# A change to a kernel

A Trainium2 kernel in raw Bass. Each change is traced through the code before it is run; then its result is given, and at the end why.

## The inputs

The reference program's inputs, by name, type and shape:

~~~text
x: float32 [4, 128, 128, 128]
L0_conv_ln0_g: float32 [128]
L0_conv_ln0_b: float32 [128]
L0_conv_ln1_g: float32 [128]
L0_conv_ln1_b: float32 [128]
L0_conv_ln2_g: float32 [128]
L0_conv_ln2_b: float32 [128]
L0_conv_W_out: float32 [128, 128]
L0_conv_W_whiten: float32 [128, 128]
L0_conv_W_key: float32 [512, 128]
L0_conv_W_recep: float32 [128, 128]
L0_conv_W_value: float32 [128, 512]
L0_ffn_W: float32 [128, 128]
L0_ffn_V: float32 [128, 128]
L0_ffn_gamma: float32 [128]
L0_ffn_beta: float32 [128]
~~~

## The kernel

This version passes the check below. Parts that the changes do not touch are left out, as marked.

~~~python
import concourse.bass as bass
from concourse import mybir
from contextlib import ExitStack
def metaformer_kernel(nc, x, ln0_g, ln0_b, ln1_g, ln1_b, ln2_g, ln2_b,
                      W_out, W_whiten, W_key, W_recep, W_value,
                      W_ffn, V_ffn, bn_gamma, bn_beta, out):
    f32, f32r, i32 = mybir.dt.float32, mybir.dt.float32r, mybir.dt.int32
    ALU, ACT, AX = mybir.AluOpType, mybir.ActivationFunctionType, mybir.AxisListType
    B, C, H, Wd = x.shape
    T = H * Wd
    N = 512
    NT = B * T // N
    TPB = T // N
    HB = W_key.shape[0] // C
    L = 16
    CPT = N // L
    NC = T // L
    BLK = N // C
    WARM = 14
    TOL = 2.0 ** -21
    G = 4
    GC = NC // G
    GT = TPB // G
    SPLIT = 1
    STAGE = 2
    STAGES = TPB // STAGE
    RING = 10
    EARLY = 8
    LN_EPS = 1e-5
    KAPPA = (1.0 + LN_EPS) ** -0.5
    EPS0 = LN_EPS * 1e-6 / (1.0 + LN_EPS)
    x_d = x.rearrange("b c h w -> b c (h w)")
    out_d = out.rearrange("b c h w -> b c (h w)")
    xp_d = nc.dram_tensor("x_prime", (C, NT * N), f32, kind="Internal").ap()
    wx_d = nc.dram_tensor("w_x", (C, NT * N), f32, kind="Internal").ap()
    ctx = ExitStack()
    with ctx:
        def sb(name, cols, dt=f32, rows=C):
            return ctx.enter_context(nc.sbuf_tensor(name, [rows, cols], dt))
        def sem(name):
            return ctx.enter_context(nc.semaphore(name))
        def sems(name, n):
            return [sem(f"{name}{i}") for i in range(n)]
# ... lines 44 to 53 left out
        rec_hi, rec_lo = sb("rec_hi", C, f32r), sb("rec_lo", C, f32r)
        wf_T = sb("wf_T", C)
        value_hi, value_lo = sb("value_hi", SPLIT * C, f32r), sb("value_lo", SPLIT * C, f32r)
        value_T = sb("value_T", (HB - SPLIT) * C)
# ... lines 58 to 65 left out
        def tile(n=1):
            at = arena_at[0]
            arena_at[0] += n
            return [arena[:, (at + k) * N:(at + k + 1) * N] for k in range(n)]
        x_in = tile(4)
        (xn,), (xg,), (u,) = (tile() for _ in range(3))
        t0, t1 = tile(2), tile(2)
        (sg,), (y1,), (gate,), (y2,) = (tile() for _ in range(4))
        xt = tile(4)
        relu = tile(HB)
        hid = tile(HB)
        recep = tile(2)
        (rkv,) = tile()
        xp = tile(2)
        (wn,) = tile()
        wx = tile(2)
        assert arena_at[0] <= TPB + (RING - EARLY) * STAGE
        last_xp, last_y = wx_buf[(B - 2) % 2], wx_buf[(B - 1) % 2]
        LNS = ("0", "1", "2", "e")
# ... lines 85 to 87 left out
        rs = {k: sb(f"rs{k}", BLK) for k in LNS}
        shift0 = sb("shift0", BLK)
        bn_parts = sb("bn_parts", NT * 6)
        bn_mv = sb("bn_mv", 2)
        bn_small = sb("bn_small", 3)
        bn_scale = sb("bn_scale", 1)
        bn_bias = sb("bn_bias", 1)
        zero_warm_y = [sb(f"warm_y{k}", 1 + NC) for k in range(2)]
        warm_y, first_y = [z[:, 1:1 + NC] for z in zero_warm_y], [z[:, 0:NC] for z in zero_warm_y]
        pre = sb("pre", NC)
        diff = ln0_rows
        agree = sb("agree", B)
        agree_all = sb("agree_all", 1)
        agree_f = sb("agree_f", 1, rows=1)
        agree_i = sb("agree_i", 1, i32, rows=1)
        banks = [ctx.enter_context(nc.psum_tensor(f"bank{k}", [C, N], f32)) for k in range(8)]
        p_x, p_u, p_xp, p_wx, p_ha, p_hb, p_y2, p_kv = banks
        p_hid = (p_hb, p_ha, p_y2, p_hb)
        rows_in, weights_in, pool_prep, dve_prep, pe_prep = (sem(n) for n in ("rows_in", "weights_in", "pool_prep", "dve_prep", "pe_prep"))
        x_loaded = sems("x_loaded", 4)
        xp_stored = sems("xp_stored", 2)
        wx_stored = sems("wx_stored", 2)
        var_ok = {k: sem(f"var{k}_ok") for k in LNS}
        mv_part = {k: sem(f"mv{k}_part") for k in LNS}
        aggr_turn = sem("aggr_turn")
        shift0_ok, u_ok, y2_ok, wn_ok, y2_lo_ok, rkv_ok, t1_ok, xt_ok, bn_ok = (
            sem(n) for n in ("shift0_ok", "u_ok", "y2_ok", "wn_ok", "y2_lo_ok", "rkv_ok", "t1_ok", "xt_ok", "bn_ok"))
        rs_ok = {k: sem(f"rs{k}_ok") for k in LNS}
        hid_lo_ok = sems("hid_lo_ok", SPLIT)
        xg_ok, t0_ok, gate_ok, xp_ok = (sem(n) for n in ("xg_ok", "t0_ok", "gate_ok", "xp_ok"))
        hid_hi_ok, hid_ok, sg_ok, y1_ok, xn_ok, y2_hi_ok, recep_ok, relu_ok, wx_ok = (
            sem(n) for n in ("hid_hi_ok", "hid_ok", "sg_ok", "y1_ok", "xn_ok", "y2_hi_ok", "recep_ok", "relu_ok", "wx_ok"))
        x_tr, t1_tr, xp_tr, u_tr, y2_tr, wn_tr = (
            sem(n) for n in ("x_tr", "t1_tr", "xp_tr", "u_tr", "y2_tr", "wn_tr"))
        att_mm, rec_mm, hid_mm, kva_mm, kv_mm, wx_mm = (
            sem(n) for n in ("att_mm", "rec_mm", "hid_mm", "kva_mm", "kv_mm", "wx_mm"))
        bn_dve, bn_pool, bn_ready = sem("bn_dve"), sem("bn_pool"), sem("bn_ready")
        wx_back = sems("wx_back", 2)
# ... lines 126 to 134 left out
        PREP_DMAS = 6 + 7
        LAG = 7
        FIRST = LAG + 3
        LOOP_END = (NT - FIRST) // 8 * 8
        def phase1(eng, step):
            for i in range(1, FIRST):
                step(0, i)
            with eng.Fori(0, LOOP_END - 7, 8) as base:
                for m in range(FIRST, FIRST + 8):
                    step(base, m)
            for i in range(FIRST + LOOP_END, NT + LAG):
                step(0, i)
        def live(base, n):
            return not isinstance(base, int) or 0 <= base + n < NT
        def wait(eng, s, count):
            if not isinstance(count, int) or count > 0:
                eng.wait_ge(s, count)
        def ring(base, m, size, each=16):
            return base * (each // size) + each * (m // size + 1)
        seq_wx = wx_even[:, 0:B * N].rearrange("c (b n) -> c b n", b=B)
# ... lines 155 to 157 left out
        def blocks(ap):
            return ap.rearrange("p (j c) -> p j c", c=C)
        def by_block(buf):
            return buf[:, :].rearrange("p (j k) -> p j k", j=BLK)
        def per_token(ap):
            return ap.unsqueeze(2).to_broadcast([C, BLK, C])
        def by_step(buf):
            return buf.rearrange("p (t s c) -> p t s c", s=L, c=CPT)
        def group_of(buf, g, s):
            return by_step(buf)[:, g * GT:(g + 1) * GT, bass.ds(s, 1), :].rearrange("p t s c -> p (t s) c")
        def wx_in(b):
            return 16 * ((TPB, 1)[b % 2] + STAGES * (b // 2))
        def stage(k):
            at = TPB + (k + RING - EARLY) % RING * STAGE
            return arena[:, at * N:(at + STAGE) * N]
        def by_dve(t):
            return t % 4 != 3
        def add_last(eng, t, done):
            at = last_xp[:, t * N:(t + 1) * N].rearrange("p (c s) -> p c s", s=L)
            eng.tensor_tensor(at, at, last_y[:, t * N:(t + 1) * N].rearrange("p (s c) -> p c s", c=CPT), ALU.add)\
               .then_inc(done, 1)
        def hidden_rest(eng, j, base, n):
            wait(eng, hid_ok, 4 * (base + n) + j + 1)
            wait(eng, hid_hi_ok, SPLIT * (base + n) + j + 1)
            wait(eng, kva_mm, base + n)
            eng.tensor_tensor(hid_lo[j], hid[j], hid_hi[j].bitcast(f32), ALU.subtract).then_inc(hid_lo_ok[j], 1)
        def cols(ap):
            return ap.rearrange("p (t c) -> p t c", c=CPT)
        block = ctx.enter_context(nc.Block())
        @block.sync
        def _(sp):
            SW = STAGE * N
            def stage_load(k):
                if k >= RING:
                    sp.wait_ge(stage_out[k % RING], 16 * (k // RING))
                sp.dma_start(stage(k), xp_d[:, k * SW:(k + 1) * SW]).then_inc(stage_in[k % RING], 16)
            def load_and_store(b, base, m):
                if live(base, m - 4):
                    wait(sp, xt_ok, base + m - 3)
                if live(base, m):
                    col = (base + m - b * TPB) * N
                    sp.dma_start(x_in[m % 4], x_d[b, :, bass.ds(col, N)]).then_inc(x_loaded[m % 4], 16)
                if live(base, m - 6):
                    wait(sp, xp_ok, base + m - 5)
                    sp.dma_start(xp_d[:, bass.ds((base + m - 6) * N, N)], xp[m % 2]).then_inc(xp_stored[m % 2], 16)
                if live(base, m - 8):
                    wait(sp, wx_ok, base + m - 7)
# ... lines 205 to 217 left out
            for b in range(B):
                if b == 3:
                    for s in xp_stored:
                        sp.wait_ge(s, 16 * TPB // 2)
                    for k in range(EARLY):
# ... lines 223 to 232 left out
            for m in range(NT, NT + 8):
                load_and_store(B - 1, 0, m)
            for s in xp_stored + wx_stored:
                sp.wait_ge(s, 16 * NT // 2)
            sp.wait_ge(bn_ok, NT)
# ... lines 238 to 240 left out
            for b in range(B - 1):
                for j in range(STAGES):
# ... lines 243 to 248 left out
                    if b + 2 < B:
                        sp.dma_start(free, wx_d[:, (b + 2) * T + at:(b + 2) * T + at + SW]).then_inc(wx_back[b % 2], 16)
                    else:
                        sp.dma_start(free, xp_d[:, (b + 1) * T + at:(b + 1) * T + at + SW]).then_inc(last_xp_in, 16)
                    if j >= 2 and j - 2 + RING < STAGES:
# ... lines 254 to 283 left out
        def _(pe):
            def turn(bank, tile):
                for j in range(BLK):
                    mm = pe.transpose(bank[:, j * C:(j + 1) * C], tile[:, j * C:(j + 1) * C], ident[:, :])
                return mm
            def mm3(bank, hi, lo, m_hi, m_lo, start=True, stop=True):
                pe.matmul(bank, lo, m_hi, start=start, stop=False)
                pe.matmul(bank, hi, m_lo, start=False, stop=False)
                return pe.matmul(bank, hi, m_hi, start=False, stop=stop)
            def mm_tokens(bank, tile, weights):
                for j in range(BLK):
                    mm = pe.matmul(bank[:, j * C:(j + 1) * C], tile[:, j * C:(j + 1) * C], weights,
                                   start=True, stop=True)
                return mm
            def step(base, m):
                n0, n1, n2, n3, n4, n5, n6 = (m - k for k in range(7))
                def hidden(j):
                    mm3(p_hid[j][:, :], key_hi[:, j * C:(j + 1) * C], key_lo[:, j * C:(j + 1) * C],
                        y2_hi[:, :], y2_lo[:, :]).then_inc(hid_mm, 1)
                def value(second):
                    for j in range(2 * second, 2 * second + 2):
                        if j < SPLIT:
                            wait(pe, hid_lo_ok[j], base + n4 + 1)
                            mm = mm3(p_kv[:, :], value_hi[:, j * C:(j + 1) * C], value_lo[:, j * C:(j + 1) * C],
                                     hid_hi[j], hid_lo[j], start=(j == 0), stop=False)
                        else:
                            wait(pe, hid_ok, 4 * (base + n4) + j + 1)
                            mm = pe.matmul(p_kv[:, :], value_T[:, (j - SPLIT) * C:(j - SPLIT + 1) * C], hid[j],
                                           start=(j == 0), stop=(j == HB - 1))
                    mm.then_inc(kv_mm if second else kva_mm, 1)
                if live(base, n0):
                    wait(pe, x_loaded[n0 % 4], ring(base, n0, 4))
                    wait(pe, xn_ok, base + n0)
                    turn(p_x, x_in[n0 % 4]).then_inc(x_tr, 1)
                if live(base, n3):
                    wait(pe, y2_ok, base + n3 + 1)
                    wait(pe, relu_ok, 4 * (base + n3) - 1)
                    turn(p_y2, y2).then_inc(y2_tr, 1)
                if live(base, n2):
                    wait(pe, gate_ok, base + n2 + 1)
                    if not live(base, n1):
                        wait(pe, t1_ok, base + n2)
                    mm_tokens(p_u, gate, out_T).then_inc(att_mm, 1)
                if live(base, n4):
                    wait(pe, rkv_ok, base + n4)
                    value(0)
                if live(base, n5):
                    wait(pe, xp_ok, base + n5 + 1)
                    if live(base, n5 - 2):
                        wait(pe, wx_ok, base + n5 - 1)
                    else:
                        wait(pe, mv_part["e"], 2 * (base + n5) - 1)
                    turn(p_xp, xp[n5 % 2]).then_inc(xp_tr, 1)
                if live(base, n4):
                    value(1)
                if live(base, n3):
                    wait(pe, y2_hi_ok, base + n3 + 1)
                    wait(pe, y2_lo_ok, base + n3 + 1)
                    mm3(p_ha[:, :], rec_hi[:, :], rec_lo[:, :], y2_hi[:, :], y2_lo[:, :]).then_inc(rec_mm, 1)
                    wait(pe, relu_ok, 4 * (base + n3))
                    hidden(0)
                if live(base, n1):
                    wait(pe, u_ok, base + n1 + 1)
                    wait(pe, t1_ok, base + n1)
                    turn(p_u, u).then_inc(u_tr, 1)
                if live(base, n2):
                    wait(pe, t1_ok, base + n2 + 1)
                    if live(base, n6):
                        wait(pe, wn_ok, base + n6 + 1)
                    else:
                        wait(pe, xt_ok, base + n2)
                    turn(p_wx, t1[n2 % 2]).then_inc(t1_tr, 1)
                if live(base, n3):
                    wait(pe, recep_ok, base + n3 + 1)
                    hidden(1)
                    hidden(2)
                if live(base, n6):
                    wait(pe, wn_ok, base + n6 + 1)
                    if live(base, n5):
                        wait(pe, mv_part["e"], 2 * (base + n5) + 1)
                    else:
                        wait(pe, wx_ok, base + n6)
                    turn(p_xp, wn).then_inc(wn_tr, 1)
                if live(base, n3):
                    wait(pe, relu_ok, 4 * (base + n3) + 1)
                    hidden(3)
                if live(base, n5):
                    if live(base, n2):
                        wait(pe, xt_ok, base + n2 + 1)
                    mm_tokens(p_wx, xp[n5 % 2], wf_T[:, :]).then_inc(wx_mm, 1)
            pe.wait_ge(pool_prep, 5)
            step(0, 0)
            pe.wait_ge(weights_in, 16 * PREP_DMAS)
            pe.wait_ge(xn_ok, 1)
            for j in range(HB):
                pe.transpose(p_x[:, j * C:(j + 1) * C], hid[0][:, j * C:(j + 1) * C], ident[:, :])
                pe.transpose(p_y2[:, j * C:(j + 1) * C], hid[1][:, j * C:(j + 1) * C], ident[:, :])
                mm = pe.transpose(p_xp[:, j * C:(j + 1) * C], hid[2][:, j * C:(j + 1) * C], ident[:, :])
            mm.then_inc(pe_prep, 1)
            pe.wait_ge(dve_prep, 7)
            pe.matmul(p_u[:, 0:C], center[:, :], ffn_T, start=True, stop=True)
            pe.matmul(p_ha[:, :], hid[3][:, 0:C], sg, start=True, stop=True)
            pe.matmul(p_hb[:, 0:C], hid[3][:, 0:C], rec_T, start=True, stop=True).then_inc(pe_prep, 1)
            pe.wait_ge(dve_prep, 12)
            for j in range(HB):
                pe.matmul(p_kv[:, j:j + 1], y1[:, j * C:(j + 1) * C], b2, start=True, stop=True)
            pe.matmul(p_kv[:, HB:HB + 1], gate[:, 0:C], b2, start=True, stop=True)
            pe.matmul(p_x[:, :], center[:, :], y2, start=True, stop=True)
            pe.matmul(p_y2[:, 0:C], center[:, :], u[:, 0:C], start=True, stop=True).then_inc(pe_prep, 1)
            pe.wait_ge(dve_prep, 17)
            phase1(pe, step)
            def v_y(g, y):
                pe.matmul(banks[g][:, 0:GC], V_T, y, start=True, stop=True).then_inc(z_mm[g], 1)
# ... lines 397 to 424 left out
        def _(dve):
            def sums(k, tile, base, n):
                wait(dve, mv_part[k], 2 * (base + n))
                for j in range(BLK):
                    s_ = dve.bn_stats(st[k][:, 6 * j:6 * j + 6], tile[:, j * C:(j + 1) * C])
                s_.then_inc(mv_part[k], 1)
            def mean_var(k, base, n):
                wait(dve, mv_part[k], 2 * (base + n) + 1)
                wait(dve, var_ok[k], base + n)
                dve.sem_inc(aggr_turn, 1)
                for j in range(BLK):
                    s_ = dve.bn_aggr(mv[k][:, 2 * j:2 * j + 2], st[k][:, 6 * j:6 * j + 6])
                s_.then_inc(mv_part[k], 1)
            def add_eps(k, eps, base, n):
                wait(dve, mv_part[k], 2 * (base + n) + 2)
                wait(dve, rs_ok[k], base + n)
                dve.tensor_scalar(veps[k][:, :], by_block(mv[k])[:, :, 1], eps, None, ALU.add).then_inc(var_ok[k], 1)
            def scale_tokens(dst, k, src):
                return dve.tensor_tensor(blocks(dst), blocks(src), per_token(rs[k][:, :]), ALU.mult)
            def step(base, m):
                n0, n1, n2, n3, n4, n5, n6, n7 = (m - k for k in range(8))
                if live(base, n0):
                    wait(dve, x_tr, base + n0 + 1)
                    sums("0", p_x, base, n0)
                    wait(dve, shift0_ok, base + n0)
                    mean_var("0", base, n0)
                    add_eps("0", EPS0, base, n0)
                if live(base, n2):
                    wait(dve, att_mm, base + n2 + 1)
                    wait(dve, t1_tr, base + n2 - 1)
                    wait(dve, y2_ok, base + n2 - 1)
                    dve.tensor_tensor(t1[n2 % 2], p_u[:, :], t0[n2 % 2], ALU.add).then_inc(t1_ok, 1)
                if live(base, n6):
                    wait(dve, rs_ok["e"], base + n6 + 1)
                    wait(dve, wx_mm, base + n6 + 1)
                    wait(dve, wn_tr, base + n6)
                    scale_tokens(wn, "e", p_wx[:, :]).then_inc(wn_ok, 1)
                if live(base, n0):
                    wait(dve, rs_ok["0"], base + n0 + 1)
                    wait(dve, xn_ok, base + n0)
                    dve.scalar_tensor_tensor(out=shift0[:, :], in0=by_block(mv["0"])[:, :, 0], scalar=-1.0,
                                             in1=rs["0"][:, :], op0=ALU.mult, op1=ALU.mult).then_inc(shift0_ok, 1)
                if live(base, n2):
                    wait(dve, t1_ok, base + n2 + 1)
                    sums("2", t1[n2 % 2], base, n2)
                if live(base, n3):
                    wait(dve, y2_hi_ok, base + n3 + 1)
                    wait(dve, hid_mm, 4 * (base + n3))
                    dve.tensor_tensor(y2_lo[:, :], p_y2[:, :], y2_hi[:, :].bitcast(f32), ALU.subtract)\
                       .then_inc(y2_lo_ok, 1)
                if live(base, n2):
                    mean_var("2", base, n2)
                if live(base, n1):
                    wait(dve, rs_ok["1"], base + n1 + 1)
                    wait(dve, u_tr, base + n1)
                    for j in range(BLK):
                        s_ = dve.tensor_scalar(u[:, j * C:(j + 1) * C], t0[n1 % 2][:, j * C:(j + 1) * C],
                                               mv["1"][:, 2 * j:2 * j + 1], rs["1"][:, j:j + 1],
                                               ALU.subtract, ALU.mult)
                    s_.then_inc(u_ok, 1)
                if live(base, n5):
                    wait(dve, xp_tr, base + n5 + 1)
                    sums("e", p_xp, base, n5)
                if live(base, n4):
                    wait(dve, kv_mm, base + n4 + 1)
                    wait(dve, recep_ok, base + n4 + 1)
                    wait(dve, xp_ok, base + n4)
                    dve.tensor_tensor(rkv, p_kv[:, :], recep[n4 % 2], ALU.mult).then_inc(rkv_ok, 1)
                if live(base, n2):
                    add_eps("2", LN_EPS, base, n2)
                if live(base, n5):
                    mean_var("e", base, n5)
                if live(base, n2):
                    wait(dve, t1_tr, base + n2 + 1)
                    wait(dve, xp_ok, base + n2 - 3)
                    dve.scalar_tensor_tensor(out=xt[n2 % 4], in0=p_wx[:, :], scalar=2.0, in1=x_in[n2 % 4],
                                             op0=ALU.mult, op1=ALU.add).then_inc(xt_ok, 1)
                if live(base, n0):
                    wait(dve, t0_ok, base + n0 + 1)
                    sums("1", t0[n0 % 2], base, n0)
                if live(base, n7):
                    wait(dve, wx_ok, base + n7 + 1)
                    dve.bn_stats(bn_parts[:, bass.ds((base + n7) * 6, 6)], wx[n7 % 2]).then_inc(bn_ok, 1)
                if live(base, n5):
                    add_eps("e", LN_EPS, base, n5)
                if live(base, n2):
                    wait(dve, rs_ok["2"], base + n2 + 1)
                    wait(dve, y2_tr, base + n2)
                    scale_tokens(y2, "2", t1[n2 % 2]).then_inc(y2_ok, 1)
                if live(base, n0):
                    wait(dve, u_ok, base + n0)
                    mean_var("1", base, n0)
                    add_eps("1", LN_EPS, base, n0)
            dve.wait_ge(pool_prep, 5)
            dve.tensor_scalar(center[:, :], ident[:, :], -1.0 / C, None, ALU.add).then_inc(dve_prep, 1)
            dve.wait_ge(rows_in, 32)
            dve.tensor_scalar(g0_row, g0_row, KAPPA, None, ALU.mult).then_inc(dve_prep, 1)
            step(0, 0)
            dve.wait_ge(weights_in, 16 * PREP_DMAS)
            dve.wait_ge(pe_prep, 1)
            dve.tensor_copy(sg, p_x[:, :]).then_inc(dve_prep, 1)
            dve.tensor_scalar(value_T[:, :], p_y2[:, SPLIT * C:], 2.0, None, ALU.mult).then_inc(dve_prep, 1)
            dve.tensor_scalar(value_hi[:, :], p_y2[:, 0:SPLIT * C], 2.0, None, ALU.mult).then_inc(dve_prep, 1)
            dve.tensor_copy(small_T[:, :], p_xp[:, :]).then_inc(dve_prep, 1)
            dve.wait_ge(dve_prep, 5)
            dve.scalar_tensor_tensor(out=value_lo[:, :], in0=p_y2[:, 0:SPLIT * C], scalar=2.0,
                                     in1=value_hi[:, :].bitcast(f32), op0=ALU.mult, op1=ALU.subtract)\
               .then_inc(dve_prep, 1)
            dve.wait_ge(pe_prep, 2)
            dve.tensor_copy(wf_T[:, :], p_u[:, 0:C]).then_inc(dve_prep, 1)
            dve.tensor_copy(y1, p_ha[:, :]).then_inc(dve_prep, 1)
            dve.tensor_copy(gate[:, 0:C], p_hb[:, 0:C]).then_inc(dve_prep, 1)
            dve.tensor_scalar(y2, p_ha[:, :], g2, None, ALU.mult).then_inc(dve_prep, 1)
            dve.tensor_scalar(u[:, 0:C], p_hb[:, 0:C], g2, None, ALU.mult).then_inc(dve_prep, 1)
            dve.wait_ge(pe_prep, 3)
            dve.tensor_copy(hid_bias[:, :], p_kv[:, 0:HB + 1]).then_inc(dve_prep, 1)
            dve.tensor_copy(key_hi[:, :], p_x[:, :]).then_inc(dve_prep, 1)
            dve.tensor_copy(rec_hi[:, :], p_y2[:, 0:C]).then_inc(dve_prep, 1)
            dve.wait_ge(dve_prep, 15)
            dve.tensor_tensor(key_lo[:, :], p_x[:, :], key_hi[:, :].bitcast(f32), ALU.subtract).then_inc(dve_prep, 1)
            dve.tensor_tensor(rec_lo[:, :], p_y2[:, 0:C], rec_hi[:, :].bitcast(f32), ALU.subtract).then_inc(dve_prep, 1)
            phase1(dve, step)
            dve.wait_ge(bn_ok, NT)
            dve.bn_aggr(bn_mv[:, :], bn_parts[:, :]).then_inc(bn_dve, 1)
            dve.wait_ge(bn_dve, 1)
            dve.tensor_scalar(bn_small[:, 0:1], bn_mv[:, 1:2], LN_EPS, None, ALU.add).then_inc(bn_dve, 1)
            dve.wait_ge(bn_pool, 1)
            dve.tensor_tensor(bn_scale[:, :], gamma, bn_small[:, 1:2], ALU.mult).then_inc(bn_dve, 1)
            dve.wait_ge(bn_dve, 3)
            dve.tensor_tensor(bn_small[:, 2:3], bn_mv[:, 0:1], bn_scale[:, :], ALU.mult).then_inc(bn_dve, 1)
            dve.wait_ge(bn_dve, 4)
            dve.tensor_tensor(bn_bias[:, :], beta, bn_small[:, 2:3], ALU.subtract).then_inc(bn_ready, 1)
            def all_agree(b):
                dve.wait_ge(checked, b + 1)
                dve.tensor_reduce(agree[:, b:b + 1], diff[:, :], AX.X, ALU.min).then_inc(agreed, 1)
            for b in range(B):
                buf = wx_buf[b % 2]
                done = b * (WARM - 1 + L)
                def argument(g, s, count):
                    dve.wait_ge(z_mm[g], count)
                    dve.scalar_tensor_tensor(out=cols(pre[:, g * GC:(g + 1) * GC]), in0=group_of(buf, g, s),
                                             scalar=bn_scale[:, 0:1], in1=cols(banks[g][:, 0:GC]),
                                             op0=ALU.mult, op1=ALU.add).then_inc(pre_ok[g], 1)
                dve.wait_ge(bn_ready, 1)
                dve.wait_ge(wx_back[b % 2], wx_in(b))
# ... lines 570 to 595 left out
            with dve.If_eq(ok, 0):
                dve.memset(seq_y_buf, 0.0).then_inc(seq_zero, 1)
                with dve.Fori(0, TPB) as t:
                    with dve.Fori(0, CPT) as c:
                        with dve.Fori(0, L) as s:
# ... lines 601 to 603 left out
                            dve.scalar_tensor_tensor(out=seq_pre_buf, in0=seq_wx[:, :, bass.ds(s * CPT + c, 1)]
                                                     .rearrange("p b o -> p (b o)"),
                                                     scalar=bn_scale[:, 0:1], in1=banks[3][:, 0:B],
                                                     op0=ALU.mult, op1=ALU.add).then_inc(seq_pre, 1)
                            dve.wait_ge(seq_y, k + 1)
                            at = seq_xp[:, :, bass.ds(c * L + s, 1)].rearrange("p b o -> p (b o)")
                            dve.tensor_tensor(at, at, seq_y_buf, ALU.add).then_inc(seq_add, 1)
            with dve.Else():
                dve.nop()
        @block.scalar
        def _(act):
            for k, v in enumerate((ln1_g, ln1_b, ln2_g, ln2_b, bn_gamma, bn_beta)):
                act.dma_start(vecs[:, k:k + 1], v.rearrange("(c o) -> c o", o=1)).then_inc(weights_in, 16)
            def step(base, m):
                n0, n1, _, n3, _, _, n6 = (m - k for k in range(7))
                def relus(blocks_):
                    for j in blocks_:
                        wait(act, hid_mm, 4 * (base + n3) + j + 1)
                        wait(act, hid_ok, 4 * (base + n3) - 3 + j)
                        if j < SPLIT:
                            wait(act, hid_hi_ok, SPLIT * (base + n3) - SPLIT + j + 1)
                        act.activation(relu[j], p_hid[j][:, :], ACT.Relu,
                                       bias=hid_bias[:, j:j + 1]).then_inc(relu_ok, 1)
                def squares(blocks_):
                    for j in blocks_:
                        wait(act, relu_ok, 4 * (base + n3) + j + 1)
                        if j < SPLIT:
                            wait(act, kva_mm, base + n3)
                            act.activation(hid_hi[j], relu[j], ACT.Square).then_inc(hid_hi_ok, 1)
                            wait(act, hid_lo_ok[j], base + n3)
                        else:
                            wait(act, kva_mm if j < 2 else kv_mm, base + n3)
                        act.activation(hid[j], relu[j], ACT.Square).then_inc(hid_ok, 1)
                if live(base, n3):
                    wait(act, y2_tr, base + n3 + 1)
                    wait(act, hid_mm, 4 * (base + n3))
                    act.activation(y2_hi[:, :], p_y2[:, :], ACT.Copy).then_inc(y2_hi_ok, 1)
                if live(base, n0):
                    wait(act, shift0_ok, base + n0 + 1)
                    wait(act, xg_ok, base + n0)
                    for j in range(BLK):
                        s_ = act.activation(xn[:, j * C:(j + 1) * C], p_x[:, j * C:(j + 1) * C], ACT.Identity,
                                            bias=shift0[:, j:j + 1], scale=rs["0"][:, j:j + 1])
                    s_.then_inc(xn_ok, 1)
                if live(base, n3):
                    wait(act, rec_mm, base + n3 + 1)
                    wait(act, rkv_ok, base + n3 - 1)
                    act.activation(recep[n3 % 2], p_ha[:, :], ACT.Sigmoid, bias=hid_bias[:, HB:HB + 1])\
                       .then_inc(recep_ok, 1)
                    relus((0,))
                if live(base, n1):
                    wait(act, u_tr, base + n1 + 1)
                    wait(act, gate_ok, base + n1)
                    act.activation(sg, p_u[:, :], ACT.Sigmoid, bias=b1, scale=g1).then_inc(sg_ok, 1)
                    act.activation(y1, p_u[:, :], ACT.Identity, bias=b1, scale=g1).then_inc(y1_ok, 1)
                if live(base, n3):
                    squares((0,))
                    relus((1,))
                    squares((1,))
                    relus((2,))
                if live(base, n6):
                    wait(act, wn_tr, base + n6 + 1)
                    wait(act, wx_stored[n6 % 2], ring(base, n6 - 2, 2))
                    wait(act, bn_ok, base + n6 - 1)
                    act.activation(wx[n6 % 2].rearrange("p (s c) -> p c s", c=CPT),
                                   p_xp[:, :].rearrange("p (c s) -> p c s", s=L), ACT.Copy).then_inc(wx_ok, 1)
                if live(base, n3):
                    relus((3,))
                    squares((2, 3))
            step(0, 0)
            act.wait_ge(dve_prep, 17)
            phase1(act, step)
            act.wait_ge(bn_ready, 1)
            for b in range(B):
                buf = wx_buf[b % 2]
                done = b * (WARM - 1 + L)
                def state(g, dst, count):
                    act.wait_ge(pre_ok[g], count)
                    act.activation(dst, cols(pre[:, g * GC:(g + 1) * GC]), ACT.Sigmoid, bias=bn_bias[:, 0:1])\
                       .then_inc(y_ok[g], 1)
                act.wait_ge(wx_back[b % 2], wx_in(b))
                if b > 1:
                    act.wait_ge(checked, b - 1)
                for g in range(G):
                    act.activation(cols(warm_y[b % 2][:, g * GC:(g + 1) * GC]), group_of(buf, g, L - WARM), ACT.Sigmoid,
                                   bias=bn_bias[:, 0:1], scale=bn_scale[:, 0:1]).then_inc(y_ok[g], 1)
# ... lines 690 to 707 left out
        def _(pool):
            pool.memset(ident[:, :], 0.0).then_inc(pool_prep, 1)
            pool.memset(neg_half[:, :], -0.5).then_inc(pool_prep, 1)
            for z in zero_warm_y:
                pool.memset(z[:, 0:1], 0.0).then_inc(pool_prep, 1)
            pool.wait_ge(pool_prep, 4)
            pool.affine_select(out=ident[:, :], in_=ident[:, :], compare_op=ALU.not_equal, fill=1.0,
                               base=0, pattern=[[-1, C]], channel_multiplier=1).then_inc(pool_prep, 1)
            def inv_root(k, readers, base, n):
                wait(pool, var_ok[k], base + n + 1)
                for s_ in readers:
                    wait(pool, s_, base + n)
                pool.tensor_tensor(rs[k][:, :], veps[k][:, :], neg_half[:, :], ALU.pow).then_inc(rs_ok[k], 1)
            def step(base, m):
                n0, n1, n2, n3, n4, n5 = (m - k for k in range(6))
                if live(base, n0):
                    inv_root("0", (xn_ok,), base, n0)
                if live(base, n1):
                    inv_root("1", (u_ok,), base, n1)
                if live(base, n0):
                    wait(pool, xn_ok, base + n0 + 1)
                    wait(pool, t0_ok, base + n0)
                    pool.tensor_tensor(xg, xn, g0_row, ALU.mult).then_inc(xg_ok, 1)
                    wait(pool, xg_ok, base + n0 + 1)
                    wait(pool, t1_ok, base + n0 - 1)
                    wait(pool, u_ok, base + n0 - 1)
                    pool.tensor_tensor(t0[n0 % 2], xg, b0_row, ALU.add).then_inc(t0_ok, 1)
                if live(base, n4):
                    wait(pool, rkv_ok, base + n4 + 1)
                    wait(pool, xt_ok, base + n4 + 1)
                    wait(pool, xp_stored[n4 % 2], ring(base, n4 - 2, 2))
                    wait(pool, wx_mm, base + n4 - 1)
                    pool.tensor_tensor(xp[n4 % 2], rkv, xt[n4 % 4], ALU.add).then_inc(xp_ok, 1)
                if live(base, n2):
                    inv_root("2", (y2_ok,), base, n2)
                if live(base, n1):
                    wait(pool, sg_ok, base + n1 + 1)
                    wait(pool, y1_ok, base + n1 + 1)
                    wait(pool, att_mm, base + n1)
                    pool.tensor_tensor(gate, y1, sg, ALU.mult).then_inc(gate_ok, 1)
                if live(base, n3):
                    hidden_rest(pool, 0, base, n3)
                if live(base, n5):
                    inv_root("e", (wn_ok,), base, n5)
            pool.wait_ge(dve_prep, 2)
            step(0, 0)
            pool.wait_ge(dve_prep, 17)
            phase1(pool, step)
            pool.wait_ge(bn_dve, 2)
            pool.tensor_tensor(bn_small[:, 1:2], bn_small[:, 0:1], neg_half[:, 0:1], ALU.pow).then_inc(bn_pool, 1)
            def compare(b):
                if b:
                    pool.wait_ge(agreed, b)
                pool.tensor_tensor(cols(diff[:, :]), by_step(wx_buf[b % 2])[:, :, L - 1, :], cols(warm_y[b % 2]),
                                   ALU.subtract).then_inc(checked_part, 1)
            def check(b):
                pool.wait_ge(checked_part, 2 * b + 1)
                pool.tensor_tensor(diff[:, :], diff[:, :], diff[:, :], ALU.mult).then_inc(checked_part, 1)
                pool.wait_ge(checked_part, 2 * b + 2)
                pool.tensor_scalar(diff[:, :], diff[:, :], TOL * TOL, None, ALU.is_le).then_inc(checked, 1)
            for b in range(B):
                for g in range(G):
                    pool.wait_ge(y_ok[g], (b + 1) * (WARM + L))
                if b < B - 1:
                    compare(b)
                    for t in range(TPB):
# ... lines 774 to 777 left out
                        pool.tensor_tensor(xp_, xp_, wx_buf[b % 2][:, t * N:(t + 1) * N]
                                           .rearrange("p (s c) -> p c s", c=CPT), ALU.add).then_inc(added, 1)
                    check(b)
            pool.wait_ge(last_xp_in, 16 * STAGES)
# ... lines 782 to 786 left out
_INS = ['x', 'L0_conv_ln0_g', 'L0_conv_ln0_b', 'L0_conv_ln1_g', 'L0_conv_ln1_b', 'L0_conv_ln2_g',
        'L0_conv_ln2_b', 'L0_conv_W_out', 'L0_conv_W_whiten', 'L0_conv_W_key', 'L0_conv_W_recep',
        'L0_conv_W_value', 'L0_ffn_W', 'L0_ffn_V', 'L0_ffn_gamma', 'L0_ffn_beta']
def kernel(**inputs):
# ... lines 791 to 795 left out
    for name in _INS:
        a = np.ascontiguousarray(inputs[name])
        arrays[f"in_{name}"] = a
        args.append(nc.dram_tensor(f"in_{name}", a.shape, mybir.dt.from_np(a.dtype), kind="ExternalInput").ap())
    out = nc.dram_tensor("out", arrays["in_x"].shape, mybir.dt.float32, kind="ExternalOutput")
# ... lines 801 to 804 left out
~~~

## The check

Each version is built for the chip and then run in the instruction-level simulator with its race detector on. The run must end, and the outputs must be finite and agree with the reference within bounds. A version can fail by a data race, a semaphore race, a deadlock, NaN or inf, wrong values, a read of memory that it has not written, or a refusal by the build. The simulator fills memory that was never written with NaN and refuses most reads of bytes that still belong to an earlier tile.

## Change 1, to the kernel above

~~~diff
--- before.py
+++ after.py
@@ -102,7 +102,7 @@
         agree_i = sb("agree_i", 1, i32, rows=1)
         banks = [ctx.enter_context(nc.psum_tensor(f"bank{k}", [C, N], f32)) for k in range(8)]
         p_x, p_u, p_xp, p_wx, p_ha, p_hb, p_y2, p_kv = banks
-        p_hid = (p_hb, p_ha, p_y2, p_hb)
+        p_hid = (p_hb, p_ha, p_hb, p_y2)
         rows_in, weights_in, pool_prep, dve_prep, pe_prep = (sem(n) for n in ("rows_in", "weights_in", "pool_prep", "dve_prep", "pe_prep"))
         x_loaded = sems("x_loaded", 4)
         xp_stored = sems("xp_stored", 2)
@@ -315,10 +315,6 @@
                     wait(pe, x_loaded[n0 % 4], ring(base, n0, 4))
                     wait(pe, xn_ok, base + n0)
                     turn(p_x, x_in[n0 % 4]).then_inc(x_tr, 1)
-                if live(base, n3):
-                    wait(pe, y2_ok, base + n3 + 1)
-                    wait(pe, relu_ok, 4 * (base + n3) - 1)
-                    turn(p_y2, y2).then_inc(y2_tr, 1)
                 if live(base, n2):
                     wait(pe, gate_ok, base + n2 + 1)
                     if not live(base, n1):
@@ -327,6 +323,19 @@
                 if live(base, n4):
                     wait(pe, rkv_ok, base + n4)
                     value(0)
+                if live(base, n3):
+                    wait(pe, y2_ok, base + n3 + 1)
+                    wait(pe, relu_ok, 4 * (base + n3))
+                    turn(p_y2, y2).then_inc(y2_tr, 1)
+                if live(base, n2):
+                    wait(pe, t1_ok, base + n2 + 1)
+                    if live(base, n6):
+                        wait(pe, wn_ok, base + n6 + 1)
+                    else:
+                        wait(pe, xt_ok, base + n2)
+                    turn(p_wx, t1[n2 % 2]).then_inc(t1_tr, 1)
+                if live(base, n4):
+                    value(1)
                 if live(base, n5):
                     wait(pe, xp_ok, base + n5 + 1)
                     if live(base, n5 - 2):
@@ -334,29 +343,22 @@
                     else:
                         wait(pe, mv_part["e"], 2 * (base + n5) - 1)
                     turn(p_xp, xp[n5 % 2]).then_inc(xp_tr, 1)
-                if live(base, n4):
-                    value(1)
                 if live(base, n3):
                     wait(pe, y2_hi_ok, base + n3 + 1)
                     wait(pe, y2_lo_ok, base + n3 + 1)
                     mm3(p_ha[:, :], rec_hi[:, :], rec_lo[:, :], y2_hi[:, :], y2_lo[:, :]).then_inc(rec_mm, 1)
-                    wait(pe, relu_ok, 4 * (base + n3))
                     hidden(0)
                 if live(base, n1):
                     wait(pe, u_ok, base + n1 + 1)
                     wait(pe, t1_ok, base + n1)
                     turn(p_u, u).then_inc(u_tr, 1)
-                if live(base, n2):
-                    wait(pe, t1_ok, base + n2 + 1)
-                    if live(base, n6):
-                        wait(pe, wn_ok, base + n6 + 1)
-                    else:
-                        wait(pe, xt_ok, base + n2)
-                    turn(p_wx, t1[n2 % 2]).then_inc(t1_tr, 1)
+                if live(base, n5):
+                    if live(base, n2):
+                        wait(pe, xt_ok, base + n2 + 1)
+                    mm_tokens(p_wx, xp[n5 % 2], wf_T[:, :]).then_inc(wx_mm, 1)
                 if live(base, n3):
                     wait(pe, recep_ok, base + n3 + 1)
                     hidden(1)
-                    hidden(2)
                 if live(base, n6):
                     wait(pe, wn_ok, base + n6 + 1)
                     if live(base, n5):
@@ -366,11 +368,8 @@
                     turn(p_xp, wn).then_inc(wn_tr, 1)
                 if live(base, n3):
                     wait(pe, relu_ok, 4 * (base + n3) + 1)
+                    hidden(2)
                     hidden(3)
-                if live(base, n5):
-                    if live(base, n2):
-                        wait(pe, xt_ok, base + n2 + 1)
-                    mm_tokens(p_wx, xp[n5 % 2], wf_T[:, :]).then_inc(wx_mm, 1)
             pe.wait_ge(pool_prep, 5)
             step(0, 0)
             pe.wait_ge(weights_in, 16 * PREP_DMAS)
@@ -446,34 +445,43 @@
                 if live(base, n0):
                     wait(dve, x_tr, base + n0 + 1)
                     sums("0", p_x, base, n0)
-                    wait(dve, shift0_ok, base + n0)
-                    mean_var("0", base, n0)
-                    add_eps("0", EPS0, base, n0)
                 if live(base, n2):
                     wait(dve, att_mm, base + n2 + 1)
                     wait(dve, t1_tr, base + n2 - 1)
                     wait(dve, y2_ok, base + n2 - 1)
                     dve.tensor_tensor(t1[n2 % 2], p_u[:, :], t0[n2 % 2], ALU.add).then_inc(t1_ok, 1)
+                if live(base, n0):
+                    wait(dve, shift0_ok, base + n0)
+                    mean_var("0", base, n0)
                 if live(base, n6):
                     wait(dve, rs_ok["e"], base + n6 + 1)
                     wait(dve, wx_mm, base + n6 + 1)
                     wait(dve, wn_tr, base + n6)
                     scale_tokens(wn, "e", p_wx[:, :]).then_inc(wn_ok, 1)
                 if live(base, n0):
+                    add_eps("0", EPS0, base, n0)
+                if live(base, n2):
+                    wait(dve, t1_ok, base + n2 + 1)
+                    sums("2", t1[n2 % 2], base, n2)
+                if live(base, n2):
+                    mean_var("2", base, n2)
+                if live(base, n0):
                     wait(dve, rs_ok["0"], base + n0 + 1)
                     wait(dve, xn_ok, base + n0)
                     dve.scalar_tensor_tensor(out=shift0[:, :], in0=by_block(mv["0"])[:, :, 0], scalar=-1.0,
                                              in1=rs["0"][:, :], op0=ALU.mult, op1=ALU.mult).then_inc(shift0_ok, 1)
                 if live(base, n2):
-                    wait(dve, t1_ok, base + n2 + 1)
-                    sums("2", t1[n2 % 2], base, n2)
+                    add_eps("2", LN_EPS, base, n2)
                 if live(base, n3):
                     wait(dve, y2_hi_ok, base + n3 + 1)
                     wait(dve, hid_mm, 4 * (base + n3))
                     dve.tensor_tensor(y2_lo[:, :], p_y2[:, :], y2_hi[:, :].bitcast(f32), ALU.subtract)\
                        .then_inc(y2_lo_ok, 1)
                 if live(base, n2):
-                    mean_var("2", base, n2)
+                    wait(dve, t1_tr, base + n2 + 1)
+                    wait(dve, xp_ok, base + n2 - 3)
+                    dve.scalar_tensor_tensor(out=xt[n2 % 4], in0=p_wx[:, :], scalar=2.0, in1=x_in[n2 % 4],
+                                             op0=ALU.mult, op1=ALU.add).then_inc(xt_ok, 1)
                 if live(base, n1):
                     wait(dve, rs_ok["1"], base + n1 + 1)
                     wait(dve, u_tr, base + n1)
@@ -482,38 +490,32 @@
                                                mv["1"][:, 2 * j:2 * j + 1], rs["1"][:, j:j + 1],
                                                ALU.subtract, ALU.mult)
                     s_.then_inc(u_ok, 1)
-                if live(base, n5):
-                    wait(dve, xp_tr, base + n5 + 1)
-                    sums("e", p_xp, base, n5)
                 if live(base, n4):
                     wait(dve, kv_mm, base + n4 + 1)
                     wait(dve, recep_ok, base + n4 + 1)
                     wait(dve, xp_ok, base + n4)
                     dve.tensor_tensor(rkv, p_kv[:, :], recep[n4 % 2], ALU.mult).then_inc(rkv_ok, 1)
-                if live(base, n2):
-                    add_eps("2", LN_EPS, base, n2)
                 if live(base, n5):
-                    mean_var("e", base, n5)
-                if live(base, n2):
-                    wait(dve, t1_tr, base + n2 + 1)
-                    wait(dve, xp_ok, base + n2 - 3)
-                    dve.scalar_tensor_tensor(out=xt[n2 % 4], in0=p_wx[:, :], scalar=2.0, in1=x_in[n2 % 4],
-                                             op0=ALU.mult, op1=ALU.add).then_inc(xt_ok, 1)
-                if live(base, n0):
-                    wait(dve, t0_ok, base + n0 + 1)
-                    sums("1", t0[n0 % 2], base, n0)
+                    wait(dve, xp_tr, base + n5 + 1)
+                    sums("e", p_xp, base, n5)
                 if live(base, n7):
                     wait(dve, wx_ok, base + n7 + 1)
                     dve.bn_stats(bn_parts[:, bass.ds((base + n7) * 6, 6)], wx[n7 % 2]).then_inc(bn_ok, 1)
-                if live(base, n5):
-                    add_eps("e", LN_EPS, base, n5)
                 if live(base, n2):
                     wait(dve, rs_ok["2"], base + n2 + 1)
                     wait(dve, y2_tr, base + n2)
                     scale_tokens(y2, "2", t1[n2 % 2]).then_inc(y2_ok, 1)
+                if live(base, n5):
+                    mean_var("e", base, n5)
+                if live(base, n0):
+                    wait(dve, t0_ok, base + n0 + 1)
+                    sums("1", t0[n0 % 2], base, n0)
                 if live(base, n0):
                     wait(dve, u_ok, base + n0)
                     mean_var("1", base, n0)
+                if live(base, n5):
+                    add_eps("e", LN_EPS, base, n5)
+                if live(base, n0):
                     add_eps("1", LN_EPS, base, n0)
             dve.wait_ge(pool_prep, 5)
             dve.tensor_scalar(center[:, :], ident[:, :], -1.0 / C, None, ALU.add).then_inc(dve_prep, 1)
@@ -661,15 +663,15 @@
                     relus((1,))
                     squares((1,))
                     relus((2,))
+                    squares((2,))
+                    relus((3,))
+                    squares((3,))
                 if live(base, n6):
                     wait(act, wn_tr, base + n6 + 1)
                     wait(act, wx_stored[n6 % 2], ring(base, n6 - 2, 2))
                     wait(act, bn_ok, base + n6 - 1)
                     act.activation(wx[n6 % 2].rearrange("p (s c) -> p c s", c=CPT),
                                    p_xp[:, :].rearrange("p (c s) -> p c s", s=L), ACT.Copy).then_inc(wx_ok, 1)
-                if live(base, n3):
-                    relus((3,))
-                    squares((2, 3))
             step(0, 0)
             act.wait_ge(dve_prep, 17)
             phase1(act, step)
@@ -724,6 +726,8 @@
                     inv_root("0", (xn_ok,), base, n0)
                 if live(base, n1):
                     inv_root("1", (u_ok,), base, n1)
+                if live(base, n2):
+                    inv_root("2", (y2_ok,), base, n2)
                 if live(base, n0):
                     wait(pool, xn_ok, base + n0 + 1)
                     wait(pool, t0_ok, base + n0)
@@ -732,14 +736,6 @@
                     wait(pool, t1_ok, base + n0 - 1)
                     wait(pool, u_ok, base + n0 - 1)
                     pool.tensor_tensor(t0[n0 % 2], xg, b0_row, ALU.add).then_inc(t0_ok, 1)
-                if live(base, n4):
-                    wait(pool, rkv_ok, base + n4 + 1)
-                    wait(pool, xt_ok, base + n4 + 1)
-                    wait(pool, xp_stored[n4 % 2], ring(base, n4 - 2, 2))
-                    wait(pool, wx_mm, base + n4 - 1)
-                    pool.tensor_tensor(xp[n4 % 2], rkv, xt[n4 % 4], ALU.add).then_inc(xp_ok, 1)
-                if live(base, n2):
-                    inv_root("2", (y2_ok,), base, n2)
                 if live(base, n1):
                     wait(pool, sg_ok, base + n1 + 1)
                     wait(pool, y1_ok, base + n1 + 1)
@@ -749,6 +745,12 @@
                     hidden_rest(pool, 0, base, n3)
                 if live(base, n5):
                     inv_root("e", (wn_ok,), base, n5)
+                if live(base, n4):
+                    wait(pool, rkv_ok, base + n4 + 1)
+                    wait(pool, xt_ok, base + n4 + 1)
+                    wait(pool, xp_stored[n4 % 2], ring(base, n4 - 2, 2))
+                    wait(pool, wx_mm, base + n4 - 1)
+                    pool.tensor_tensor(xp[n4 % 2], rkv, xt[n4 % 4], ALU.add).then_inc(xp_ok, 1)
             pool.wait_ge(dve_prep, 2)
             step(0, 0)
             pool.wait_ge(dve_prep, 17)
~~~

### Trace

1. The hunks, in order:
 - `p_hid` becomes `(p_hb, p_ha, p_hb, p_y2)`: banks of hidden(2) and hidden(3) swap.
 - PE: `turn(p_y2, y2)` moves after value(0), its wait raised from `4n3-1` to `4n3`. `turn(p_wx, t1)` moves up, and value(1) goes ahead of `turn(p_xp, xp)`. `mm_tokens(p_wx, ...)` moves from the end to before hidden(1). hidden(2) goes after `relu_ok 4n3+1`.
 - DVE: mean/eps/xt/sums("e") reordered.
 - ACT: squares 2, relu 3, square 3 come before the `wx` copy.
 - Pool: `inv_root("2")` moves earlier, `xp` last.

2. Hidden banks: can hidden(2) overwrite p_hb before relu 0 reads it? `wait(pe, relu_ok, 4 * (base + n3) + 1)` precedes it. hidden(3) overwrites p_y2. Its readers are y2_hi and y2_lo, and both `n3 + 1` counts are waited before the receptance matmul. At n3=1, `turn(p_y2)` needs relu_ok 4, which is relu 3 of tile 0, the last reader of p_y2. The same wait covers relu 2 on p_hb before hidden(0), and relu 1 on p_ha before `mm3`. These banks are ordered.

3. ACT and Pool: relu 3 waits hid_mm `4n3+4`. PE reaches hidden(3) after the wn turn, whose waits are wn_ok and `mv_part["e"]` `2n5+1`; DVE gives both without waiting for relu 3. Square 2 waits `kv_mm` n3, given by value(1) earlier in the same PE step. ACT's wx copy comes later, but PE asks only for wx_ok `n5-1`, a copy of the previous step. No cycle there.

4. Does the DVE order deadlock with Pool at a middle trip, m=20? Pool: rs0 (tile 20), rs1 (19), rs2 (18). add_eps 2 follows shift0, which needs only rs0 and xn_ok 20. Then xg and t0 need ACT's xn 20, behind y2_hi 17, which needs y2_tr 18; PE gives that after att and value(0). sums("1") needs t0, before which Pool has no wait on eps e. inv_root("e") follows gate and hidden_rest; xp 16 needs rkv 16, issued earlier on DVE. PE's xp turn needs xp 15 from step 19. No cycle appears.

5. p_wx in steady state, m=20: the t1 turn of tile 18 waits wn_ok 15 (tile 14 read), then `mm_tokens` of tile 15 waits xt_ok 19 (tile 18 read). Ordered. Head, m=5: tile 0 waits xt_ok 4. Ordered too.

6. p_wx in the tail: what protects it when n2 is not live? phase1 runs its last steps with base 0 up to m=NT+6. At m=NT+3, n2=NT+1 and n3=NT are dead; n5=NT-2 and n6=NT-3 live. `if live(base, n2): wait(pe, xt_ok, ...)` is skipped, and so is the t1 turn with its wn_ok wait. In the old order, `wait(pe, wn_ok, base + n6 + 1)` in the wn turn's block stood before `mm_tokens`; now it stands after.

7. Does another wait order it? The bank holds wx_mm of tile NT-3, written at m=NT+2. Its reader is DVE's `scale_tokens(wn, "e", p_wx[:, :])` at m=NT+3. PE at NT+3 before `mm_tokens` passes: rkv_ok NT-1 (DVE step NT+2), hid_ok and hid_lo_ok of tile NT-1 (ACT and Pool step NT+2), xp_ok NT-1 (Pool step NT+2), wx_ok NT-3 (tile NT-4, ACT step NT+2). None follows DVE's wn of step NT+3. Pool's rs e for tile NT-3 precedes xp NT-2 on Pool, so it releases DVE's read but does not report that read finished.

8. At m=NT+2, y2_lo_ok NT is waited and y2_lo follows wn in DVE's strict FIFO, so that step has some cover. At m=NT+4 (n5=NT-1, n6=NT-2) only xp_ok NT and wx_ok NT-2 are waited: the same gap again.

9. What follows: PE writes all of p_wx while VectorE may be reading it. The Trainium skill's PSUM page states that a TensorE write and a VectorE read of one bank and quadrant at once raise a collision, and asks for semaphore guards per bank. A late read would also take the next tile's data.

10. Forecast: head and steady state look ordered, without a deadlock. The unguarded `mm_tokens` against wn's read in steps NT+3 and NT+4 has no ordering path on any schedule, so a race on p_wx is expected to be reported first; wrong values would be only a possible later symptom.

Verdict before the run: it fails with a data race (chance of passing: 6 in 100).

### Result

The version failed with a data race.

~~~text
PsumBankConflict: PSUM bank conflict (core 0): PE WRITE(bank3) and the earlier DVE READ(bank3) both use PSUM bank 3, partitions 0-31, and nothing orders them: the earlier instruction is DVE instruction #6136 and engine PE is only synchronized with DVE instructions through #6135.
Prior Instruction I-5999 : DVE TensorTensor wait:S[wn_tr]>=125 out=[dt.float32@arena_set+16384:[[26624, 128], [1, 512]]] in=[dt.float32@bank3_set:[[512, 128], [1, 512]], dt.float32@rse_set:[[4, 128], [1, 4], [0, 128]]] op=AluOpType.mult  update:S[wn_ok]++1
Current Instruction I-3197 :  PE Matmult out=[dt.float32@bank3_set:[[512, 128], [1, 128]]] in=[dt.float32@wf_T_set:[[128, 128], [1, 128]], dt.float32@arena_set+15360:[[26624, 128], [1, 128]]] start_tensor_calc=True stop_tensor_calc=True tile_size=(128, 128) tile_position=(0, 0) 
~~~

## Trying a fix

Steps 6 and 7 found this. Bank3 is `p_wx`; the DVE TensorTensor is `scale_tokens(wn, ...)` of tile 125 (`wn_tr` >= 125), the PE Matmult is `mm_tokens`. PE is synchronized only through #6135, not the read, #6136. The tail needs `wn_ok` before `mm_tokens`.

~~~diff
--- before.py
+++ after.py
@@ -356,4 +356,6 @@
                     if live(base, n2):
                         wait(pe, xt_ok, base + n2 + 1)
+                    else:
+                        wait(pe, wn_ok, base + n6 + 1)
                     mm_tokens(p_wx, xp[n5 % 2], wf_T[:, :]).then_inc(wx_mm, 1)
                 if live(base, n3):
~~~

With n5 live and n2 dead, n6 is live, and `wn_ok` n6+1 reports exactly the last read of `p_wx`, in all three tail steps. That read needs `wx_mm`, `rs_ok` and `wn_tr` counts from the previous step, so the added wait closes no cycle. Other steps are unchanged: there the t1 turn already waits. The remaining risk is a second fault in the large reordering, which the recounted bank and buffer waits do not show. Chance of passing: 90 in 100.

The patched version passed the check.

The pass bears out the added `wait(pe, wn_ok, base + n6 + 1)`, though the patched version was not run on a chip. It cures the fault: `mm_tokens` now follows the real last read of `p_wx`. At NT+2 the wait adds nothing, since `y2_lo_ok` already covers that read. In the two later steps it gives up only the overlap that was the fault. The matmul keeps its earlier place, and the printed lines show no other place to mend.

## Why change 1 failed

The deciding rule, in the message and on the Trainium skill's PSUM page alike, is that two engines' accesses to one bank and quadrant need ordering. Before the change, the wn turn's `wn_ok` wait stood ahead of `mm_tokens` in PE's step, so it covered the tail as well. On a chip. By that page an overlap there raises a collision and corrupts reads, so the missing wait is a real hazard; this was not run.

The trace in hindsight. Steps 6 and 7 decided it: the skipped `xt_ok` wait, the moved `wn_ok` wait, and the list of PE's remaining waits, which hold on a recount. The failing run settles the first gap, which is step NT+3 if NT is 128 (inferred; NT's value is not printed), and fits step 8's point that NT+2 has cover. It did not report the second gap, at NT+4; in the patched version the same new line closes it with `wn_ok` NT-1. The passing run also shows no deadlock, as steps 3 and 4 argued.

To carry over. When a matmul moves earlier in a software-pipelined step, list the waits it now precedes, and for each tail step where a `live` guard drops the substitute wait, check that some wait still orders the bank's last read before the matmul, either on that read itself or on a later completion that follows it, as `y2_lo_ok` does at NT+2.
